# A change to a kernel

A Trainium2 kernel in raw Bass. Each change is traced through the code before it is run; then its result is given, and at the end why.

## The inputs

The reference program's inputs, by name, type and shape:

~~~text
L0_attn_x: float32 [8, 1024, 128]
L0_attn_ln_gamma: float32 [128]
L0_attn_ln_beta: float32 [128]
L0_attn_phazor_re: float32 [128]
L0_attn_phazor_im: float32 [128]
L0_attn_phazor_init_re: float32 [128]
L0_attn_phazor_init_im: float32 [128]
L0_attn_last_conv_re: float32 [128]
L0_attn_last_conv_im: float32 [128]
L0_attn_w1: float32 [128, 512]
L0_attn_b1: float32 [512]
L0_attn_w2: float32 [512, 128]
L0_attn_b2: float32 [128]
L0_ffn_router_w: float32 [8, 128]
L0_ffn_w1: float32 [8, 256, 128]
L0_ffn_b1: float32 [8, 256]
L0_ffn_w2: float32 [8, 128, 256]
L0_ffn_b2: float32 [8, 128]
~~~

## The kernel

This version passes the check below. Parts that the changes do not touch are left out, as marked.

~~~python
import concourse.bass as bass
from concourse import mybir
from contextlib import ExitStack
BATCHES, LENGTH, D = 8, 1024, 128
FF = 512
EXPERTS, EF = 8, 256
TILE = 128
TPB = LENGTH // TILE
TOKENS = BATCHES * LENGTH
HALF = 512
FC = FF // 128
EC = EF // 128
EPS = 1e-5
(GAMMA, BETA, P_RE, P_IM, INIT_RE, INIT_IM, LAST_RE, LAST_IM) = range(8)
B1 = 8
MB1 = B1 + FC
MB2 = MB1 + EXPERTS * EC
COLS = MB2 + EXPERTS
EXP_HALVINGS = 7
EXP_DEGREE = 10
EXP_LARGEST = 104.0
LARGE = 3.0e38
STEP = 32
POWERS = 10
SPARE = 8
PAIRS = [(a, b) for a in range(EXPERTS) for b in range(a + 1, EXPERTS)]
NP = len(PAIRS)
ROW = 272
REGION = TOKENS + TILE
ZERO_ROW = NP * REGION
PACK = 11
GROUP = 4
NOWHERE = 2 * ZERO_ROW
R_RES, R_PA, R_PB, R_ID = D, 2 * D, 2 * D + 1, 2 * D + 2
EARLY_BATCHES = 6
EARLY = (EARLY_BATCHES * LENGTH - NP * (TILE - 1)) // TILE
TILES = (TOKENS + NP * (TILE - 1)) // TILE
SKIPPED = 1 << 16
ROWBUFS = 3
INS = 8
OUTS = 4
RING = 4
def block_moe_kernel(nc, x, cols, w1, w2, b2, router, mw1, mw2, out):
# ... lines 44 to 48 left out
    ALU = mybir.AluOpType
    ACT = mybir.ActivationFunctionType
    AX = mybir.AxisListType.X
# ... lines 52 to 54 left out
    with ctx, nc.allow_low_precision(reason="counts of at most 64 are whole in bf16"):
        def sb(name, shape, dt=f32):
            return ctx.enter_context(nc.sbuf_tensor(name, shape, dt))
        def sem(name):
            return ctx.enter_context(nc.semaphore(name))
# ... lines 60 to 68 left out
        ident = sb("ident", [128, 128])
        h_hi = sb("h_hi", [128, LENGTH], f32r)
        h_lo = sb("h_lo", [128, LENGTH], f32r)
        mw1_c = sb("mw1_c", [128, EXPERTS * EF])
        mw2_sb = sb("mw2_sb", [128, EXPERTS * EC * D])
        b2_all = sb("b2_all", [128, EXPERTS * EF])
        work = sb("work", [128, 18, LENGTH])
        def slot(k):
            return work[:, k, :]
        def tiled(ap):
            return ap.rearrange("p (j d) -> p j d", d=D)
        in_re, in_im, out_re, out_im = slot(0), slot(1), slot(2), slot(3)
        hn, xn = tiled(slot(4)), tiled(slot(5))
        u, vr, vi = slot(6), slot(7), slot(8)
        x1, h2 = [tiled(slot(9)), tiled(slot(13))], tiled(slot(10))
        silu = [slot(11), slot(12)]
        xm_t = slot(14)
        w1_sb, w1_g = work[:, 15, 0:FF], work[:, 15, FF:2 * FF]
        mw1_sb = work[:, 16:18, :].rearrange("p a b -> p (a b)")
        diag = work[:, 9:11, :].rearrange("p a b -> p (a b)")
        diag2 = slot(11)
        ring = [mw1_sb[:, k * 2 * EF:(k + 1) * 2 * EF] for k in range(RING)]
        b2_rows, b2_lo = work[0:2, 12, 0:HALF], work[0:2, 12, HALF:LENGTH]
        b2_hi = h_hi[0:2, 0:HALF]
        b2_first = work[0:2, 13, 0:HALF]
        rows = [sb(f"rows{q}", [128, TPB, ROW]) for q in range(ROWBUFS)]
        mag = sb("mag", [128, 7])
        abs_p, decay_factor = mag[:, 3:4], mag[:, 6:7]
        inv_abs = sb("inv_abs", [128, 1])
        start_v = sb("start_v", [128, 4])
        neg_init_re = sb("neg_init_re", [128, 1])
        yk = sb("yk", [128, EXP_DEGREE])
        zz = sb("zz", [128, POWERS, 2])
        sq = sb("sq", [128, 4])
        low_high = sb("low_high", [128, 2, 2, STEP])
        prod = sb("prod", [128, 4, 2, STEP])
        stats0 = sb("stats0", [128, TPB, 6])
        stats1 = sb("stats1", [128, TPB, 6])
        stats2 = sb("stats2", [128, TPB, 6])
        mom0 = [sb(f"mom0{q}", [128, TPB, 2]) for q in range(2)]
        mom1 = sb("mom1", [128, TPB, 2])
        mom2 = sb("mom2", [128, TPB, 2])
        half_pow = sb("half_pow", [128, TPB])
# ... lines 112 to 139 left out
        before = [sb(f"before{q}", [128, NP], bf16) for q in range(2)]
# ... lines 141 to 193 left out
        sorted_dram = nc.dram_tensor("sorted_rows", (NP * REGION + TILE, ROW), f32, kind="Internal").ap()
        def bank(name, k=1):
            return ctx.enter_context(nc.psum_tensor(name, [128, k * HALF], f32))
# ... lines 197 to 217 left out
        s_vc = sem("vector_const_order")
# ... lines 219 to 225 left out
        s_tab = sem("tables_ready")
        s_wsplit = sem("weights_split")
        s_aw = sem("scalar_weight_order")
        s_whi = sem("weights_high")
# ... lines 230 to 232 left out
        s_fold = sem("bias_folded")
        s_folded = sem("folded_weights_ready")
        s_po = sem("pool_order")
        s_vo = sem("vector_order")
# ... lines 237 to 241 left out
        s_u = sem("u_ready")
        s_ui = sem("u_im_ready")
        s_vi = sem("v_im_ready")
        s_ti = sem("out_im_ready")
        s_conv = sem("conv_ready")
        s_t2 = sem("conv_turned")
# ... lines 248 to 251 left out
        s_t3 = sem("h2_turned")
        s_hi = sem("h_hi_ready")
# ... lines 254 to 290 left out
        LAST = BATCHES - 1
        def after(eng, semaphore, count):
            if count > 0:
                eng.wait_ge(semaphore, count)
        def batch_of(t, b):
            return t[:, b * TPB:(b + 1) * TPB, :]
        def tile_of(t, b, j):
            return t[:, b * TPB + j, :]
        def half(ap, h):
            return ap[:, h * HALF:(h + 1) * HALF]
        fast = [low_high[:, m, 0:1, :].to_broadcast([128, STEP, STEP]) for m in range(2)]
        slow = [low_high[:, m, 1, :].unsqueeze(2).to_broadcast([128, STEP, STEP]) for m in range(2)]
        def grid(ap):
            return ap.rearrange("p (h l) -> p h l", l=STEP)
        def live(b):
            return 0 <= b <= LAST
        def live_tile(s):
            return 0 <= s < TILES
        def xm_of(b):
            return rows[b % ROWBUFS][:, :, 0:D]
        def x2_of(b):
            return rows[b % ROWBUFS][:, :, R_RES:R_RES + D]
# ... lines 313 to 328 left out
        def both_experts(packed):
            at = (EXPERTS - 1) * EF
            return packed & at, (packed >> PACK) & at
        def tile_range(stage):
            return (0, EARLY) if stage == 0 else (EARLY, TILES)
# ... lines 334 to 373 left out
        def _(pool):
            g = nc.gpsimd
            made, ordered = [0], [0]
            def link(ins):
                made[0] += 1
                ins.then_inc(s_pc, 1)
                pool.wait_ge(s_pc, made[0])
            def then(ins):
                ins.then_inc(s_po, 1)
                ordered[0] += 1
                pool.wait_ge(s_po, ordered[0])
            g.memset(half_pow[:, :], 0.5)
            g.memset(neg_half[:, :], -0.5)
# ... lines 387 to 390 left out
            g.affine_select(out=ident[:, :], in_=ident[:, :], compare_op=ALU.not_equal, fill=1.0, base=0,
                            pattern=[[-1, 128]], channel_multiplier=1).then_inc(s_ident, 1)
            pool.wait_ge(s_par, 16)
            link(g.tensor_tensor(mag[:, 0:2], par[:, P_RE:P_RE + 2], par[:, P_RE:P_RE + 2], ALU.mult))
            link(g.tensor_tensor(mag[:, 2:3], mag[:, 0:1], mag[:, 1:2], ALU.add))
# ... lines 396 to 399 left out
            g.memset(ones_f[:, :], 1.0).then_inc(s_flat, 1)
            def decay():
                pool.wait_ge(s_mag, 1)
                y, q = mag[:, 4:5], mag[:, 5:6]
                link(g.tensor_scalar(y, abs_p, EXP_LARGEST, None, ALU.min))
# ... lines 405 to 412 left out
                for _ in range(EXP_HALVINGS):
                    link(g.tensor_scalar(q, q, 2.0, q, ALU.add, ALU.mult))
                g.tensor_scalar(decay_factor, q, 1.0, None, ALU.add).then_inc(s_decay, 1)
            def sort_constants():
                g.memset(strict[:, :], 1.0)
                g.memset(ones_b[:, :], 1.0)
                g.memset(first_n[:, :], 0.0)
                for q in range(ROWBUFS):
                    g.memset(rows[q][:, :, R_ID + 1:], 0.0)
                g.iota(token[:, :], [[TILE, BATCHES * TPB]], base=0, channel_multiplier=1)
                g.iota(spill_i[:, :], [[TILE, NP]], base=TILE, channel_multiplier=0)
                g.iota(all_i[:, :], [[TOKENS, NP]], base=0, channel_multiplier=0)
                g.memset(zeros[:, :], 0.0).then_inc(s_zeros, 1)
                g.iota(thr_i[:, :], [[TILE, BATCHES * TPB]], base=TILE, channel_multiplier=0)
                g.iota(slot_i[:, :], [[1, TILES]], base=0, channel_multiplier=0)
                g.iota(row_i[:, :], [[TILE, TILES]], base=TILE, channel_multiplier=-1)
                g.iota(base_i[:, :], [[0, 1]], base=TILE - NOWHERE, channel_multiplier=REGION)
                link(g.iota(pair_i[:, :], [[0, 1]], base=0, channel_multiplier=1))
                link(g.affine_select(out=strict[:, :], in_=strict[:, :], compare_op=ALU.is_gt, fill=0.0, base=0,
                                     pattern=[[1, 128]], channel_multiplier=-1))
                g.tensor_copy(strict_b[:, :], strict[:, :])
                g.tensor_copy(region_b[:, 0, :], all_i[:, :])
                g.tensor_copy(region_b[:, 1, :], spill_i[:, :])
                g.tensor_copy(thr[:, :], thr_i[:, :])
                g.tensor_copy(slot_n[:, :], slot_i[:, :])
                g.tensor_scalar(first_n[0:1, :], slot_i[0:1, :], float(TILE), float(NOWHERE), ALU.mult, ALU.add)
                g.tensor_copy(row_n[:, :], row_i[:, :])
                g.tensor_copy(base_t[:, :], base_i[:, :])
                g.tensor_copy(pair_t[:, :], pair_i[:, :]).then_inc(s_const, 1)
            def x0_scales(b):
                pool.wait_ge(s_x0m, b + 1)
                after(pool, s_sc0, b)
                after(pool, s_hn, b - 1)
                after(pool, s_xn, b - 1)
                var = mom0[b % 2][:, :, 1]
                g.tensor_tensor(var_eps[:, 0, :], var, eps[:, :], ALU.add)
                g.tensor_tensor(tmp[:, 2, :], mom0[b % 2][:, :, 0], neg_one[:, :], ALU.mult)
                then(g.tensor_scalar(var_eps[:, 1, :], var, 1.0 + EPS, EPS * EPS, ALU.mult, ALU.add))
                then(g.tensor_tensor(scale0[b % 2][:, :, :].rearrange("p a b -> p (a b)"),
                                     var_eps[:, :, :].rearrange("p a b -> p (a b)"), neg_half[:, :], ALU.pow))
                g.tensor_tensor(shift0[b % 2][:, :, :], tmp[:, 2:3, :].to_broadcast([128, 2, TPB]), scale0[b % 2][:, :, :],
                                ALU.mult).then_inc(s_sc0, 1)
            def x1_scales(b):
                pool.wait_ge(s_x1m, b + 1)
                after(pool, s_h2, b)
                g.tensor_tensor(tmp[:, 0, :], mom1[:, :, 0], neg_one[:, :], ALU.mult)
                then(g.tensor_tensor(tmp[:, 1, :], mom1[:, :, 1], eps[:, :], ALU.add))
                then(g.tensor_tensor(scale1[:, :], tmp[:, 1, :], neg_half[:, 0:TPB], ALU.pow))
                g.tensor_tensor(shift1[:, :], tmp[:, 0, :], scale1[:, :], ALU.mult).then_inc(s_sc1, 1)
            def x2_scales(b):
                pool.wait_ge(s_x2m, b + 1)
                after(pool, s_xm, b)
                g.tensor_tensor(tmp[:, 6, :], mom2[:, :, 0], neg_one[:, :], ALU.mult)
                then(g.tensor_tensor(tmp[:, 7, :], mom2[:, :, 1], eps[:, :], ALU.add))
                then(g.tensor_tensor(scale2[:, :], tmp[:, 7, :], neg_half[:, 0:TPB], ALU.pow))
                g.tensor_tensor(shift2[:, :], tmp[:, 6, :], scale2[:, :], ALU.mult).then_inc(s_sc2, 1)
            def sort_rows(b, tiles):
                if tiles[0] == 0:
                    pool.wait_ge(s_pos, b + 1)
                    pool.wait_ge(s_prob, b + 1)
                    pool.wait_ge(s_xm, b + 1)
                for j in tiles:
                    g.indirect_dma_start(sorted_dram, bass.IndirectOffsetOnAxis(pos[b % 2][:, j:j + 1], 0),
                                         rows[b % ROWBUFS][:, j, :], None).then_inc(s_sort[b], 16)
            def iteration(i):
                b0, b1, b2, b3, chosen_b = i - 1, i + 1, i + 2, i + 3, i - 2
                if live(b1):
                    x1_scales(b1)
                if live(b0):
                    x2_scales(b0)
                if live(b3):
                    x0_scales(b3)
                if live(chosen_b):
                    sort_rows(chosen_b, range(TPB))
            decay()
            x0_scales(0)
            x0_scales(1)
            sort_constants()
            x1_scales(0)
            x0_scales(2)
            for i in range(LAST + 1):
                iteration(i)
            def store(s):
                pool.wait_ge(s_o, s + 1)
                k = s % OUTS
                g.indirect_dma_start(out_rows, bass.IndirectOffsetOnAxis(out_id[k][:, :], 0), result[k][:, :], None,
                                     bounds_check=TOKENS - 1, oob_is_err=False).then_inc(s_put[k], 16)
            x2_scales(LAST)
            for s in range(TILES + 1):
                if live_tile(s - 1):
                    store(s - 1)
                if Tail.positions_sixth <= s < Tail.positions_sixth + 4:
                    k = 2 * (s - Tail.positions_sixth)
                    sort_rows(LAST - 1, range(k, k + 2))
                if Tail.positions < s <= Tail.positions + TPB:
                    k = s - Tail.positions - 1
                    sort_rows(LAST, range(k, k + 1))
        @block.scalar
        def _(a):
            s_ = nc.scalar
            a.wait_ge(s_par, 16)
            def load_table(function, k):
                s_.activation(spare_a[:, k:k + 1], par[:, BETA:BETA + 1], function)
            load_table(ACT.Silu, 0)
            def silu_act(b, c):
                for h in range(2):
                    k = b * 2 * FC + 2 * c + h
                    a.wait_ge(s_up, k + 1)
                    after(a, s_dn, b * FC + (c - 1))
                    s_.activation(half(silu[c % 2], h), up_p[k % 3][:, :], ACT.Silu, bias=b1_all[:, c:c + 1])\
                        .then_inc(s_silu, 1)
            def conv_input(b):
                a.wait_ge(s_t1, b + 1)
                after(a, s_ui, b)
                s_.activation(u, turn_p[:, :], ACT.Identity, bias=par[:, BETA:BETA + 1],
                              scale=par[:, GAMMA:GAMMA + 1]).then_inc(s_u, 1)
            def x1_norm(b):
                a.wait_ge(s_sc1, b + 1)
                after(a, s_t3, b)
                for j in range(TPB):
                    last = s_.activation(h2[:, j, :], x1[b % 2][:, j, :], ACT.Identity, bias=shift1[:, j:j + 1],
                                         scale=scale1[:, j:j + 1])
                last.then_inc(s_h2, 1)
            def high(b):
                a.wait_ge(s_t3, b + 1)
                after(a, s_up, b * 2 * FC)
                s_.activation(h_hi[:, :], turn_p[:, :], ACT.Copy).then_inc(s_hi, 1)
            def x0_norm(b):
                a.wait_ge(s_sc0, b + 1)
                after(a, s_t1, b)
                for j in range(TPB):
                    last = s_.activation(hn[:, j, :], tile_of(resid, b, j), ACT.Identity,
                                         bias=shift0[b % 2][:, 1, j:j + 1], scale=scale0[b % 2][:, 1, j:j + 1])
                last.then_inc(s_hn, 1)
            def x0_plain_norm(b):
                after(a, s_x1, b)
                for j in range(TPB):
                    last = s_.activation(xn[:, j, :], tile_of(resid, b, j), ACT.Identity,
                                         bias=shift0[b % 2][:, 0, j:j + 1], scale=scale0[b % 2][:, 0, j:j + 1])
                last.then_inc(s_xn, 1)
            def x2_norm(b):
                a.wait_ge(s_sc2, b + 1)
                for j in range(TPB):
                    last = s_.activation(xm_of(b)[:, j, :], x2_of(b)[:, j, :], ACT.Identity, bias=shift2[:, j:j + 1],
                                         scale=scale2[:, j:j + 1])
                last.then_inc(s_xm, 1)
            def xm_copy(b):
                a.wait_ge(s_t4, b + 1)
                after(a, s_rt, b)
                s_.activation(xm_t, turn_p[:, :], ACT.Copy).then_inc(s_xmt, 1)
            def probabilities(b):
                q = rows[b % ROWBUFS]
                a.wait_ge(s_gap, b + 1)
                s_.activation(th[:, :, :], gap[:, :, :], ACT.Tanh).then_inc(s_tanh, 1)
                a.wait_ge(s_tanh, b + 1)
                s_.activation(q[:, :, R_PA:R_PA + 1], th[:, :, :], ACT.Identity, bias=half_pow[:, 0:1], scale=0.5)
                s_.activation(q[:, :, R_PB:R_PB + 1], th[:, :, :], ACT.Identity, bias=half_pow[:, 0:1], scale=-0.5)\
                    .then_inc(s_prob, 1)
            def iteration(i):
                b0, b1, b2, b3, chosen_b = i - 1, i + 1, i + 2, i + 3, i - 2
                if live(i):
                    silu_act(i, 0)
                    silu_act(i, 1)
                if live(b2):
                    conv_input(b2)
                if live(b1):
                    x1_norm(b1)
                if live(i):
                    silu_act(i, 2)
                if live(chosen_b):
                    probabilities(chosen_b)
                if live(b0):
                    x2_norm(b0)
                    xm_copy(b0)
                if live(i):
                    silu_act(i, 3)
                if live(b1):
                    high(b1)
                if live(b2):
                    x0_plain_norm(b2)
                if live(b3):
                    x0_norm(b3)
            def bias_diagonals():
                a.wait_ge(s_flat, 1)
                s_.activation(centre_f[:, :], ident[:, :], ACT.Identity, bias=neg_mean[:, :])
                for k in range(EXPERTS * EC):
                    s_.activation(diag[:, k * 128:(k + 1) * 128], ident[:, :], ACT.Copy,
                                  scale=par[:, MB1 + k:MB1 + k + 1])
                for e in range(EXPERTS):
                    last = s_.activation(diag2[:, e * D:(e + 1) * D], ident[:, :], ACT.Copy,
                                         scale=par[:, MB2 + e:MB2 + e + 1])
                last.then_inc(s_diag, 1)
            def folded_copies():
                for k in range(4):
                    a.wait_ge(s_fold, k + 1)
                    s_.activation(half(mw1_c, k), (up_p + [route_p])[k][:, :], ACT.Copy).then_inc(s_folded, 1)
                for k in range(2):
                    a.wait_ge(s_fold, 4 + k + 1)
                    rows_of = b2_all[:, k * 4 * EF:(k + 1) * 4 * EF].rearrange("p (e f) -> p e f", f=EF)
                    s_.activation(rows_of[:, :, 0:D], up_p[k][:, :].rearrange("p (e d) -> p e d", d=D), ACT.Copy)\
                        .then_inc(s_folded, 1)
# ... lines 614 to 625 left out
            s_.activation(in_re, out_re, ACT.Copy, scale=par[:, INIT_RE:INIT_RE + 1])
            s_.activation(vi, out_re, ACT.Copy, scale=par[:, INIT_IM:INIT_IM + 1]).then_inc(s_ire, 1)
            x0_norm(1)
            x0_plain_norm(0)
# ... lines 630 to 639 left out
            def x_copy(s):
                a.wait_ge(s_xt, s + 1)
                after(a, s_mid, s - 1)
                s_.activation(xt[s % 2][:, :], xt_p, ACT.Identity, bias=one_col[:, :]).then_inc(s_xs, 1)
            def gelu(s):
                a.wait_ge(s_mid, s + 1)
                after(a, s_y, s - 1)
                s_.activation(hid_t[s % 2][:, :], mid_p[s % 2][:, :], ACT.Gelu).then_inc(s_gelu, 1)
            def weights(s):
                if s == 0:
                    a.wait_ge(s_table, 1)
                    a.wait_ge(s_folded, 4)
                if s == EARLY:
                    a.wait_ge(s_table, 2)
                if s % GROUP == 0:
                    n = min(GROUP, TILES - s)
                    a.load(packed_a[s // GROUP % 2][0:n], table[32:33, s:s + n])
                at = both_experts(a.snap(packed_a[s // GROUP % 2][s % GROUP]))
                after(a, s_mid, s - RING + 1)
                for k in range(2):
                    last = s_.activation(ring[s % RING][:, k * EF:(k + 1) * EF], mw1_c[:, bass.ds(at[k], EF)], ACT.Copy)
                last.then_inc(s_rw, 1)
# ... lines 662 to 677 left out
        def _(pe):
            t = nc.tensor
            def turned(src, done):
                for j in range(TPB):
                    last = t.transpose(turn_p[:, j * TILE:(j + 1) * TILE], src(j), ident[:, :])
                last.then_inc(done, 1)
            def mlp_up(b, c):
                if c == 0:
                    pe.wait_ge(s_lo, b + 1)
                k = slice(c * 128, (c + 1) * 128)
                for h in range(2):
                    n = b * 2 * FC + 2 * c + h
                    after(pe, s_silu, n - 2)
                    dst = up_p[n % 3][:, :]
                    t.matmul(dst, w1_hi[:, k], half(h_lo, h), start=True, stop=False)
                    t.matmul(dst, w1_hi[:, k], half(h_hi, h), start=False, stop=False)
                    t.matmul(dst, w1_lo[:, k], half(h_hi, h), start=False, stop=True).then_inc(s_up, 1)
# ... lines 695 to 708 left out
            def conv_turn(b):
                pe.wait_ge(s_conv, b + 1)
                if b == 0:
                    pe.wait_ge(s_u, 2)
                after(pe, s_lo, b)
                turned(lambda j: vi[:, j * TILE:(j + 1) * TILE], s_t2)
            def hn_turn(b):
                pe.wait_ge(s_hn, b + 1)
                if b == 1:
                    pe.wait_ge(s_u, 1)
                else:
                    after(pe, s_x1, b)
                turned(lambda j: hn[:, j, :], s_t1)
            def h2_turn(b):
                pe.wait_ge(s_h2, b + 1)
                if live(b + 1):
                    pe.wait_ge(s_u, b + 2)
                after(pe, s_xmt, b - 1)
                turned(lambda j: h2[:, j, :], s_t3)
            def xm_turn(b):
                pe.wait_ge(s_xm, b + 1)
                if live(b + 3):
                    pe.wait_ge(s_u, b + 4)
                if b == LAST:
                    pe.wait_ge(s_table, 1)
                turned(lambda j: xm_of(b)[:, j, :], s_t4)
            def route(b):
                pe.wait_ge(s_xmt, b + 1)
                after(pe, s_pos, b)
                for j in range(TPB):
                    last = t.matmul(logit_p[:, j, :], xm_t[:, j * TILE:(j + 1) * TILE], router_sb[:, :],
                                    start=True, stop=True)
                last.then_inc(s_rt, 1)
# ... lines 742 to 758 left out
            def tile_counts(stage):
                b = EARLY_BATCHES if stage == 0 else BATCHES
                pe.wait_ge(s_chosen, b)
                if stage == 0:
                    pe.wait_ge(s_xmt, b - 1)
                else:
                    pe.wait_ge(s_xmt, BATCHES)
                t.matmul(count_p, before[b % 2][:, :], ones_b[:, 0:1], start=True, stop=True)\
                    .then_inc(s_tc, 1)
            def tile_sums(stage):
                pe.wait_ge(s_tn, stage + 1)
                t.matmul(sum_p, strict[0:NP, 0:NP], n_tiles[:, :], start=True, stop=True).then_inc(s_ts, 1)
            def tile_facts(stage):
                pe.wait_ge(s_tf, stage + 1)
                n = tile_range(stage)[1] - tile_range(stage)[0]
                t.matmul(fact_p[:, 0:n], facts[:, :], inside[:, 0:n], start=True, stop=True)
                t.matmul(valid_p[:, 0:n], valid_b[:, :], inside[:, 0:n], start=True, stop=True).then_inc(s_tp, 1)
            def iteration(i):
                b0, b1, b2, chosen_b = i - 1, i + 1, i + 2, i - 2
                early = i == 0
                if early:
                    mlp_up(i, 0)
                if live(b1):
                    conv_turn(b1)
                if live(i):
                    if not early:
                        mlp_up(i, 0)
                    mlp_up(i, 1)
                if live(b2):
                    hn_turn(b2)
                if live(i):
                    mlp_down(i, 0)
                    mlp_up(i, 2)
                if live(chosen_b):
                    place(chosen_b)
                    if chosen_b == EARLY_BATCHES - 1:
                        tile_counts(0)
                if live(i):
                    mlp_down(i, 1)
                    if chosen_b == EARLY_BATCHES - 1:
                        tile_sums(0)
                if live(b0):
                    if chosen_b == EARLY_BATCHES - 1:
                        tile_facts(0)
                        pe.wait_ge(s_table, 1)
                    xm_turn(b0)
                if live(i):
                    mlp_up(i, 3)
                if live(b1):
                    h2_turn(b1)
                if live(i):
                    mlp_down(i, 2)
                if live(b0):
                    route(b0)
                if live(i):
                    mlp_down(i, 3)
# ... lines 815 to 824 left out
            for k in range(4):
                dst = (up_p + [route_p])[k][:, :]
                t.matmul(dst, centre_f[:, :], half(mw1_sb, k), start=True, stop=False)
                t.matmul(dst, mean_f[:, :], half(diag, k), start=False, stop=True).then_inc(s_fold, 1)
            hn_turn(1)
            for k in range(2):
                pe.wait_ge(s_folded, k + 1)
                t.matmul(up_p[k][:, :], ones_f[:, :], half(diag2, k), start=True, stop=True).then_inc(s_fold, 1)
            conv_turn(0)
            h2_turn(0)
            pe.wait_ge(s_wsplit, 1)
            pe.wait_ge(s_b1, 1)
            pe.wait_ge(s_folded, 6)
            for i in range(0, LAST + 1):
                iteration(i)
            def tile_up(s):
                pe.wait_ge(s_xs, s + 1)
                pe.wait_ge(s_rw, s + 1)
                if s < 2:
                    pe.wait_ge(s_silu, BATCHES * 2 * FC)
                after(pe, s_gelu, s - 1)
                for c in range(2 * EC):
                    last = t.matmul(mid_p[s % 2][:, c * TILE:(c + 1) * TILE], ring[s % RING][:, c * 128:(c + 1) * 128],
                                    xt[s % 2][:, :], start=True, stop=True)
                last.then_inc(s_mid, 1)
            def tile_turn(s):
                pe.wait_ge(s_in[s % INS], 16 * (s // INS + 1))
                if s == 0:
                    pe.wait_ge(s_x2, BATCHES)
                after(pe, s_xs, s)
                t.transpose(xt_p, tin[s % INS][:, 0:D], ident[:, :]).then_inc(s_xt, 1)
            def tile_down(s, a_at, b_at):
                pe.wait_ge(s_gelu, s + 1)
                after(pe, s_o, s - 1)
                for c in range(2 * EC):
                    e = c // EC
                    at = (a_at, b_at)[e] + (c % EC) * D
                    last = t.matmul(y_p[s % 2][:, e * D:(e + 1) * D], hid_t[s % 2][:, c * 128:(c + 1) * 128],
                                    mw2_sb[:, bass.ds(at, D)], start=c % EC == 0, stop=c % EC == EC - 1,
                                    skip_group_check=True)
                last.then_inc(s_y, 1)
            def experts_of(s):
                if s == 0:
                    pe.wait_ge(s_table, 1)
                if s == EARLY:
                    pe.wait_ge(s_table, 2)
                if s % GROUP == 0:
                    n = min(GROUP, TILES - s)
                    pe.load(packed_pe[s // GROUP % 2][0:n], table[32:33, s:s + n])
                return both_experts(pe.snap(packed_pe[s // GROUP % 2][s % GROUP]))
# ... lines 875 to 901 left out
        def _(v):
            d = nc.vector
            made, taken, ordered, chose, tabled = [0], [0], [0], [0], [0]
            def link(ins, meanwhile=None):
                made[0] += 1
                ins.then_inc(s_vc, 1)
                if meanwhile is not None:
                    meanwhile()
                v.wait_ge(s_vc, made[0])
            def mark(ins):
                ins.then_inc(s_vo, 1)
                ordered[0] += 1
                return ordered[0]
            def then(ins):
                v.wait_ge(s_vo, mark(ins))
            def chain(ins):
                ins.then_inc(s_tv, 1)
                chose[0] += 1
                v.wait_ge(s_tv, chose[0])
            def chain_t(ins):
                ins.then_inc(s_tv2, 1)
                tabled[0] += 1
                v.wait_ge(s_tv2, tabled[0])
            def take_wait():
                taken[0] += 1
                k = taken[0] % SPARE
                d.memset(spare_v[:, k:k + 1], 0.0)
            def statistics(src, stats, tiles=range(TPB)):
                take_wait()
                for j in tiles:
                    last = d.bn_stats(stats[:, j, :], src(j))
                return last
            def aggregates(stats, mom, done):
                take_wait()
                for j in range(TPB):
                    last = d.bn_aggr(mom[:, j, :], stats[:, j, :])
                last.then_inc(done, 1)
            def moments(src, stats, mom, done):
                then(statistics(src, stats))
                aggregates(stats, mom, done)
            def x2_sum(b):
                v.wait_ge(s_dn, (b + 1) * FC)
                if live(b - ROWBUFS):
                    v.wait_ge(s_sort[b - ROWBUFS], 16 * TPB)
                d.tensor_tensor(x2_of(b), tiled(down_p[:, :]), batch_of(resid, b), ALU.add).then_inc(s_x2, 1)
            def x2_stats(b):
                v.wait_ge(s_x2, b + 1)
                after(v, s_sc2, b)
                moments(lambda j: x2_of(b)[:, j, :], stats2, mom2, s_x2m)
            def x1_sum(b):
                v.wait_ge(s_t2, b + 1)
                v.wait_ge(s_xn, b + 1)
                after(v, s_h2, b - 1)
                if b == 0:
                    v.wait_ge(s_fold, 4)
                d.tensor_tensor(x1[b % 2], xn, tiled(turn_p[:, :]), ALU.add).then_inc(s_x1, 1)
                v.wait_ge(s_x1, b + 1)
                after(v, s_sc1, b)
                moments(lambda j: x1[b % 2][:, j, :], stats1, mom1, s_x1m)
            def x_statistics(b):
                v.wait_ge(s_x, b * 16 + 16)
                after(v, s_x0m, b)
                return mark(statistics(lambda j: tile_of(resid, b, j), stats0))
            def x_moments(b, counted):
                v.wait_ge(s_vo, counted)
                after(v, s_sc0, b - 1)
                aggregates(stats0, mom0[b % 2], s_x0m)
            def rotate_re(b):
                v.wait_ge(s_u, b + 1)
                after(v, s_conv, b)
                return mark(d.tensor_tensor(vr, u, in_re, ALU.mult))
            def rotate_im(b):
                after(v, s_t2, b)
                d.tensor_tensor(vi, u, in_im, ALU.mult).then_inc(s_ui, 1)
            def scans(b, rotated):
                decay = decay_factor.to_broadcast([128, LENGTH])
                v.wait_ge(s_vo, rotated)
                then(d.tensor_tensor_scan(vr, decay, vr, start_v[:, 0:1], ALU.mult, ALU.add))
                v.wait_ge(s_ui, b + 1)
                d.tensor_tensor_scan(vi, decay, vi, start_v[:, 1:2], ALU.mult, ALU.add).then_inc(s_vi, 1)
                then(d.tensor_tensor(vr, vr, out_re, ALU.mult))
                v.wait_ge(s_vi, b + 1)
                d.tensor_tensor(vi, vi, out_im, ALU.mult).then_inc(s_ti, 1)
            def convolution(b):
                v.wait_ge(s_ti, b + 1)
                d.tensor_tensor(vi, vr, vi, ALU.subtract).then_inc(s_conv, 1)
            def low(b):
                v.wait_ge(s_hi, b + 1)
                d.tensor_tensor(h_lo[:, :], turn_p[:, :], h_hi[:, :].bitcast(f32), ALU.subtract).then_inc(s_lo, 1)
            def wide(ap, n=EXPERTS):
                return ap.to_broadcast([128, TPB, n])
            def choose(b):
                v.wait_ge(s_rt, b + 1)
                chain(d.tensor_reduce(best[:, :, :], logit_p, AX, ALU.max))
                chain(d.tensor_tensor(scored[:, :, :], logit_p, wide(best[:, :, :]), ALU.is_equal))
                chain(d.tensor_tensor(scored[:, :, :], scored[:, :, :], wide(order[:, :, :]), ALU.mult))
                chain(d.tensor_reduce(pick1[:, :, :], scored[:, :, :], AX, ALU.max))
                chain(d.tensor_tensor(first[:, :, :], scored[:, :, :], wide(pick1[:, :, :]), ALU.is_equal))
                chain(d.scalar_tensor_tensor(out=masked[:, :, :], in0=first[:, :, :], scalar=-LARGE, in1=logit_p,
                                             op0=ALU.mult, op1=ALU.add))
                chain(d.tensor_reduce(runner[:, :, :], masked[:, :, :], AX, ALU.max))
# ... lines 1003 to 1014 left out
                if b == 0:
                    d.tensor_copy(before[1][:, :], in_batch[:, :]).then_inc(s_chosen, 1)
                else:
                    if b == LAST:
                        v.wait_ge(s_tc, 1)
                    d.tensor_tensor(before[(b + 1) % 2][:, :], before[b % 2][:, :], in_batch[:, :], ALU.add)\
                        .then_inc(s_chosen, 1)
            def positions(b):
                v.wait_ge(s_place, b + 1)
                chain(d.tensor_tensor(placed[:, :, :], place_p, chosen[:, :, :], ALU.mult))
                d.tensor_copy(rows[b % ROWBUFS][:, :, R_ID:R_ID + 1].bitcast(u32), batch_of2(token, b))
                if live(b - 2):
                    v.wait_ge(s_sort[b - 2], 16 * TPB)
                d.tensor_reduce(pos[b % 2][:, :].unsqueeze(2), placed[:, :, :], AX, ALU.add).then_inc(s_pos, 1)
            def batch_of2(ap, b):
                return ap[:, b * TPB:(b + 1) * TPB].unsqueeze(2)
            def pair_facts():
                v.wait_ge(s_const, 1)
                chain_t(d.tensor_scalar(run_cmp[:, :], run_start[:, :], pair_t[:, :], None, ALU.is_le))
                d.tensor_reduce(ab_sum[:, 0:1], run_cmp[:, :], AX, ALU.add)
                chain_t(d.tensor_tensor(run_cmp[:, :], run_cmp[:, :], run_weight[:, :], ALU.mult))
                chain_t(d.tensor_reduce(ab_sum[:, 1:2], run_cmp[:, :], AX, ALU.add))
                chain_t(d.tensor_tensor(ab_sum[:, 1:2], ab_sum[:, 1:2], pair_t[:, :], ALU.add))
                chain_t(d.tensor_scalar(ab_sum[:, 1:2], ab_sum[:, 1:2], float(EF << PACK), float(EF << PACK),
                                        ALU.mult, ALU.add))
                d.scalar_tensor_tensor(out=facts[:, 32:33], in0=ab_sum[:, 0:1], scalar=float(EF), in1=ab_sum[:, 1:2],
                                       op0=ALU.mult, op1=ALU.add)
            def tile_numbers(stage):
                v.wait_ge(s_tc, stage + 1)
                chain_t(d.tensor_copy(cnt[:, :], count_p))
                chain_t(d.tensor_scalar(reached[:, :], thr[:, :], 0.0 if stage == 0 else 1.0 - TILE, cnt[:, :],
                                        ALU.add, ALU.is_le))
                if stage == 0:
                    d.tensor_reduce(n_tiles[:, :], reached[:, :], AX, ALU.add).then_inc(s_tn, 1)
                else:
                    chain_t(d.tensor_reduce(n_tiles[:, :], reached[:, :], AX, ALU.add))
                    d.tensor_tensor(n_tiles[:, :], n_tiles[:, :], used[:, :], ALU.subtract).then_inc(s_tn, 1)
                v.wait_ge(s_tn, stage + 1)
            def tile_windows(stage):
                n = tile_range(stage)[1] - tile_range(stage)[0]
                v.wait_ge(s_ts, stage + 1)
                chain_t(d.tensor_copy(low_n[:, :], sum_p))
                if stage == 0:
                    chain_t(d.tensor_scalar(used[:, :], low_n[:, :], -1.0, float(EARLY), ALU.mult, ALU.add))
                    chain_t(d.tensor_scalar(used[:, :], used[:, :], 0.0, n_tiles[:, :], ALU.max, ALU.min))
                    chain_t(d.tensor_scalar(shift_n[:, :], low_n[:, :], -1.0, None, ALU.mult))
                else:
                    chain_t(d.tensor_tensor(shift_n[:, :], used[:, :], low_n[:, :], ALU.subtract))
                chain_t(d.tensor_tensor(high_n[:, :], low_n[:, :], n_tiles[:, :], ALU.add))
                d.tensor_scalar(facts[:, 0:1], shift_n[:, :], float(TILE), base_t[:, :], ALU.mult, ALU.add)
                chain_t(d.scalar_tensor_tensor(out=valid[:, :], in0=shift_n[:, :], scalar=-float(TILE), in1=cnt[:, :],
                                               op0=ALU.mult, op1=ALU.add))
                d.tensor_copy(valid_b[:, :], valid[:, :].to_broadcast([NP, 128]))
                chain_t(d.tensor_scalar(above[:, 0:n], slot_n[:, 0:n], low_n[:, :], None, ALU.is_ge))
                d.scalar_tensor_tensor(out=inside[:, 0:n], in0=slot_n[:, 0:n], scalar=high_n[:, :], in1=above[:, 0:n],
                                       op0=ALU.is_lt, op1=ALU.mult).then_inc(s_tf, 1)
            def tile_table(stage):
                low_s, high_s = tile_range(stage)
                n = high_s - low_s
                v.wait_ge(s_tp, stage + 1)
                d.tensor_tensor(fact_n[:, 0:n], fact_p[:, 0:n], first_n[:, 0:n], ALU.add)
                d.tensor_tensor(back_n[:, 0:n], valid_p[0:1, 0:n], row_n[0:1, 0:n], ALU.subtract)
                chain_t(d.tensor_tensor(beyond[:, 0:n], valid_p[:, 0:n], row_n[:, 0:n], ALU.is_lt))
                chain_t(d.scalar_tensor_tensor(out=fact_n[0:1, 0:n], in0=back_n[:, 0:n], scalar=0.0, in1=fact_n[0:1, 0:n],
                                               op0=ALU.min, op1=ALU.add))
                d.tensor_scalar(table[0:1, low_s:high_s], fact_n[0:1, 0:n], float(ZERO_ROW), None, ALU.min)
                d.tensor_copy(table[32:33, low_s:high_s], fact_n[32:33, 0:n])
                d.tensor_scalar(mask[:, low_s:high_s], beyond[:, 0:n], float(SKIPPED), None, ALU.mult)\
                    .then_inc(s_table, 1)
                v.wait_ge(s_table, stage + 1)
            def iteration(i):
                b0, b1, b2, b4, chosen_b = i - 1, i + 1, i + 2, i + 4, i - 2
                if live(b0):
                    x2_sum(b0)
                if live(b1):
                    x1_sum(b1)
                if live(b0):
                    x2_stats(b0)
                if live(chosen_b):
                    choose(chosen_b)
                if live(b4):
                    counted = x_statistics(b4)
                if live(b2):
                    rotated = rotate_re(b2)
                    rotate_im(b2)
                if live(b4):
                    x_moments(b4, counted)
                if live(chosen_b):
                    positions(chosen_b)
                if live(b2):
                    scans(b2, rotated)
                if chosen_b == EARLY_BATCHES - 1:
                    tile_numbers(0)
                    tile_windows(0)
                    tile_table(0)
                if live(b1):
                    low(b1)
                if live(b2):
                    convolution(b2)
            def weights():
                v.wait_ge(s_whi, 1)
                link(d.tensor_tensor(b2_lo, b2_rows, b2_hi.bitcast(f32), ALU.subtract))
                d.scalar_tensor_tensor(out=b2_hi_lo[:, :], in0=b2_lo, scalar=ident[0:2, 1:2], in1=b2_first,
                                       op0=ALU.mult, op1=ALU.add)
                d.tensor_tensor(w1_lo[:, :], w1_g, w1_hi[:, :].bitcast(f32), ALU.subtract).then_inc(s_wsplit, 1)
                v.wait_ge(s_b1raw, 1)
                d.tensor_tensor(b1_all[:, :], down_p[:, 0:FC], par[:, B1:B1 + FC], ALU.add).then_inc(s_b1, 1)
            def tables(early):
                v.wait_ge(s_mag, 1)
                link(d.reciprocal(inv_abs[:, :], abs_p))
                link(d.tensor_scalar(zz[:, 0, :], par[:, P_RE:P_RE + 2], inv_abs[:, :], None, ALU.mult))
                for k in range(1, POWERS):
                    d.tensor_tensor(sq[:, 0:2], zz[:, k - 1, :], zz[:, k - 1, :], ALU.mult)
                    last = d.tensor_tensor(sq[:, 2:3], zz[:, k - 1, 0:1], zz[:, k - 1, 1:2], ALU.mult)
                    link(last, lambda: early(k))
                    d.tensor_tensor(zz[:, k, 0:1], sq[:, 0:1], sq[:, 1:2], ALU.subtract)
                    link(d.tensor_scalar(zz[:, k, 1:2], sq[:, 2:3], 2.0, None, ALU.mult))
                    if k % 2 == 0 or k == POWERS - 1:
                        link(d.tensor_tensor(sq[:, 0:2], zz[:, k, :], zz[:, k, :], ALU.mult))
                        link(d.tensor_tensor(sq[:, 3:4], sq[:, 0:1], sq[:, 1:2], ALU.add))
                        link(d.tensor_scalar(sq[:, 3:4], sq[:, 3:4], -0.5, 1.5, ALU.mult, ALU.add))
                        link(d.tensor_scalar(zz[:, k, :], zz[:, k, :], sq[:, 3:4], None, ALU.mult))
                link(d.tensor_scalar(start_v[:, 0:2], par[:, LAST_RE:LAST_RE + 2], zz[:, 0, 0:1], None, ALU.mult))
                link(d.tensor_scalar(start_v[:, 2:4], par[:, LAST_RE:LAST_RE + 2], zz[:, 0, 1:2], None, ALU.mult))
                d.tensor_tensor(start_v[:, 0:1], start_v[:, 0:1], start_v[:, 3:4], ALU.subtract)
                d.tensor_tensor(start_v[:, 1:2], start_v[:, 1:2], start_v[:, 2:3], ALU.add)
                re, im = low_high[:, 0, :, :], low_high[:, 1, :, :]
                d.memset(re[:, :, 0:1], 1.0)
                link(d.memset(im[:, :, 0:1], 0.0))
                d.tensor_scalar(neg_init_re[:, :], par[:, INIT_RE:INIT_RE + 1], -1.0, None, ALU.mult)
                n, k = 1, 0
                while n < STEP:
                    z_re = zz[:, k::POWERS // 2, 0:1].to_broadcast([128, 2, n])
                    z_im = zz[:, k::POWERS // 2, 1:2].to_broadcast([128, 2, n])
                    p = [prod[:, m, :, 0:n] for m in range(4)]
                    d.tensor_tensor(p[0], re[:, :, 0:n], z_re, ALU.mult)
                    d.tensor_tensor(p[1], im[:, :, 0:n], z_im, ALU.mult)
                    d.tensor_tensor(p[2], re[:, :, 0:n], z_im, ALU.mult)
                    link(d.tensor_tensor(p[3], im[:, :, 0:n], z_re, ALU.mult))
                    d.tensor_tensor(re[:, :, n:2 * n], p[0], p[1], ALU.subtract)
                    last = d.tensor_tensor(im[:, :, n:2 * n], p[2], p[3], ALU.add)
                    n, k = 2 * n, k + 1
                    if n < STEP:
                        link(last)
                link(last)
                d.tensor_tensor(grid(out_re), slow[0], fast[0], ALU.mult)
                link(d.tensor_tensor(grid(vr), slow[1], fast[1], ALU.mult))
                d.tensor_tensor(out_re, out_re, vr, ALU.subtract).then_inc(s_ore, 1)
                d.tensor_tensor(grid(out_im), slow[0], fast[1], ALU.mult)
                link(d.tensor_tensor(grid(in_im), slow[1], fast[0], ALU.mult))
                link(d.tensor_tensor(out_im, out_im, in_im, ALU.add))
                v.wait_ge(s_ire, 1)
                d.scalar_tensor_tensor(out=in_im, in0=out_im, scalar=neg_init_re[:, :], in1=vi,
                                       op0=ALU.mult, op1=ALU.add)
                d.scalar_tensor_tensor(out=in_re, in0=out_im, scalar=par[:, INIT_IM:INIT_IM + 1], in1=in_re,
                                       op0=ALU.mult, op1=ALU.add).then_inc(s_tab, 1)
            def first_moments(k):
                if k == 2:
# ... lines 1173 to 1179 left out
                if k == 2 + TPB // 2:
                    v.wait_ge(s_vo, 1)
                    aggregates(stats0, mom0[0], s_x0m)
                if k == POWERS - 1:
                    x_moments(1, x_statistics(1))
            def flat_constants():
                for e in range(EXPERTS):
                    d.memset(order[:, :, e:e + 1], float(2 ** (EXPERTS - 1 - e)))
                for k, (p, q) in enumerate(PAIRS):
                    d.memset(pair_code[:, :, k:k + 1], float(2 ** (EXPERTS - 1 - p) + 2 ** (EXPERTS - 1 - q)))
                for k in range(1, EXPERTS - 1):
                    d.memset(run_start[:, k - 1:k], float(PAIRS.index((k, k + 1))))
                    d.memset(run_weight[:, k - 1:k], float(k + 1 - EXPERTS))
                link(d.memset(facts[:, :], 0.0))
            flat_constants()
            v.wait_ge(s_par, 16)
            tables(first_moments)
            v.wait_ge(s_decay, 1)
            v.wait_ge(s_tab, 1)
            rotated = rotate_re(0)
            rotate_im(0)
            scans(0, rotated)
            weights()
            convolution(0)
            rotated = rotate_re(1)
            x1_sum(0)
            rotate_im(1)
            x_moments(2, x_statistics(2))
            scans(1, rotated)
            low(0)
            convolution(1)
            x_moments(3, x_statistics(3))
            iteration(0)
            pair_facts()
            for i in range(1, LAST + 1):
                iteration(i)
            def experts_of(s):
                if s == EARLY:
                    v.wait_ge(s_table, 2)
                if s % GROUP == 0:
                    n = min(GROUP, TILES - s)
                    v.load(packed_v[s // GROUP % 2][0:n], table[32:33, s:s + n])
                return both_experts(v.snap(packed_v[s // GROUP % 2][s % GROUP]))
            def part(s, e):
                return tin[s % INS][:, (R_PA, R_PB)[e]:(R_PA, R_PB)[e] + 1]
            def first_bias(s):
                at[s] = experts_of(s)
                v.wait_ge(s_in[s % INS], 16 * (s // INS + 1))
                after(v, s_o, s - 1)
                d.scalar_tensor_tensor(out=biased[s % 2][:, :], in0=b2_all[:, bass.ds(at[s][0], D)], scalar=part(s, 0),
                                       in1=tin[s % INS][:, R_RES:R_RES + D], op0=ALU.mult, op1=ALU.add)\
                    .then_inc(s_b0, 1)
            def second_bias(s):
                v.wait_ge(s_b0, s + 1)
                d.scalar_tensor_tensor(out=biased[s % 2][:, :], in0=b2_all[:, bass.ds(at.pop(s)[1], D)],
                                       scalar=part(s, 1), in1=biased[s % 2][:, :], op0=ALU.mult, op1=ALU.add)\
                    .then_inc(s_b9, 1)
                after(v, s_put[s % OUTS], 16 * (s // OUTS))
                d.tensor_tensor(out_id[s % OUTS][:, :], tin[s % INS][:, R_ID:R_ID + 1].bitcast(u32), mask[:, s:s + 1],
                                ALU.bitwise_or)
            def first_expert(s):
                v.wait_ge(s_y, s + 1)
                v.wait_ge(s_b9, s + 1)
                d.scalar_tensor_tensor(out=biased[s % 2][:, :], in0=y_p[s % 2][:, 0:D], scalar=part(s, 0),
                                       in1=biased[s % 2][:, :], op0=ALU.mult, op1=ALU.add).then_inc(s_o1, 1)
            def second_expert(s):
                v.wait_ge(s_o1, s + 1)
                d.scalar_tensor_tensor(out=result[s % OUTS][:, :], in0=y_p[s % 2][:, D:2 * D], scalar=part(s, 1),
                                       in1=biased[s % 2][:, :], op0=ALU.mult, op1=ALU.add).then_inc(s_o, 1)
# ... lines 1249 to 1276 left out
def kernel(**inputs):
# ... lines 1278 to 1287 left out
    arrays = {
# ... lines 1289 to 1292 left out
        "b2": np.tile(p[a + "b2"], (2, HALF // D)),
# ... lines 1294 to 1299 left out
    args = [nc.dram_tensor(k, v.shape, mybir.dt.from_np(v.dtype), kind="ExternalInput").ap()
            for k, v in arrays.items()]
    args.append(nc.dram_tensor("out", (BATCHES, LENGTH, D), mybir.dt.float32, kind="ExternalOutput").ap())
# ... lines 1303 to 1305 left out
~~~

## The check

Each version is built for the chip and then run in the instruction-level simulator with its race detector on. The run must end, and the outputs must be finite and agree with the reference within bounds. A version can fail by a data race, a semaphore race, a deadlock, NaN or inf, wrong values, a read of memory that it has not written, or a refusal by the build. The simulator fills memory that was never written with NaN and refuses most reads of bytes that still belong to an earlier tile.

## Change 1, to the kernel above

~~~diff
--- before.py
+++ after.py
@@ -87,6 +87,7 @@
         mw1_sb = work[:, 16:18, :].rearrange("p a b -> p (a b)")
         diag = work[:, 9:11, :].rearrange("p a b -> p (a b)")
         diag2 = slot(11)
+        spare_rotated = slot(11), slot(14)
         ring = [mw1_sb[:, k * 2 * EF:(k + 1) * 2 * EF] for k in range(RING)]
         b2_rows, b2_lo = work[0:2, 12, 0:HALF], work[0:2, 12, HALF:LENGTH]
         b2_hi = h_hi[0:2, 0:HALF]
@@ -488,6 +489,11 @@
             x0_scales(0)
             x0_scales(1)
             sort_constants()
+            pool.wait_ge(s_u, 2)
+            pool.wait_ge(s_tab, 1)
+            g.tensor_tensor(spare_rotated[1], u, in_im, ALU.mult)
+            pool.wait_ge(s_fold, 6)
+            g.tensor_tensor(spare_rotated[0], u, in_re, ALU.mult).then_inc(s_ui, 1)
             x1_scales(0)
             x0_scales(2)
             for i in range(LAST + 1):
@@ -975,10 +981,16 @@
                 d.tensor_tensor(vi, u, in_im, ALU.mult).then_inc(s_ui, 1)
             def scans(b, rotated):
                 decay = decay_factor.to_broadcast([128, LENGTH])
-                v.wait_ge(s_vo, rotated)
-                then(d.tensor_tensor_scan(vr, decay, vr, start_v[:, 0:1], ALU.mult, ALU.add))
+                if rotated:
+                    v.wait_ge(s_vo, rotated)
+                else:
+                    after(v, s_conv, b)
+                    after(v, s_t2, b)
+                    v.wait_ge(s_ui, b + 1)
+                re, im = (vr, vi) if rotated else spare_rotated
+                then(d.tensor_tensor_scan(vr, decay, re, start_v[:, 0:1], ALU.mult, ALU.add))
                 v.wait_ge(s_ui, b + 1)
-                d.tensor_tensor_scan(vi, decay, vi, start_v[:, 1:2], ALU.mult, ALU.add).then_inc(s_vi, 1)
+                d.tensor_tensor_scan(vi, decay, im, start_v[:, 1:2], ALU.mult, ALU.add).then_inc(s_vi, 1)
                 then(d.tensor_tensor(vr, vr, out_re, ALU.mult))
                 v.wait_ge(s_vi, b + 1)
                 d.tensor_tensor(vi, vi, out_im, ALU.mult).then_inc(s_ti, 1)
@@ -1104,6 +1116,7 @@
                 if live(b2):
                     scans(b2, rotated)
                 if chosen_b == EARLY_BATCHES - 1:
+                    pair_facts()
                     tile_numbers(0)
                     tile_windows(0)
                     tile_table(0)
@@ -1199,18 +1212,15 @@
             rotated = rotate_re(0)
             rotate_im(0)
             scans(0, rotated)
+            convolution(0)
+            x_moments(2, x_statistics(2))
+            x1_sum(0)
             weights()
-            convolution(0)
-            rotated = rotate_re(1)
-            x1_sum(0)
-            rotate_im(1)
-            x_moments(2, x_statistics(2))
-            scans(1, rotated)
+            scans(1, None)
             low(0)
             convolution(1)
             x_moments(3, x_statistics(3))
             iteration(0)
-            pair_facts()
             for i in range(1, LAST + 1):
                 iteration(i)
             def experts_of(s):
~~~

### Trace

1. The diff in order.
- Hunk 1 adds the name `spare_rotated = slot(11), slot(14)`. Slot 11 is also `silu[0]` and `diag2`; slot 14 is also `xm_t`.
- Hunk 2 adds Pool waits on `s_u` 2, `s_tab` 1 and `s_fold` 6, two products of `u` into slots 14 and 11, and an increment of `s_ui`.
- Hunk 3 gives `scans` a branch for `rotated=None`, touching `vr`, `vi`, `s_conv`, `s_t2` and `s_ui`.
- Hunk 4 calls `pair_facts()` inside `iteration`, at `chosen_b == 5`.
- Hunk 5 reorders the Vector prologue. `convolution(0)`, the batch 2 moments and `x1_sum(0)` now precede `weights()`; `rotate_re(1)` and `rotate_im(1)` go, and the early `pair_facts()` goes.

2. Are the new Pool operands legal? `u` (slot 6), `in_re`, `in_im` and both destinations are f32 SBUF views of [128, 1024]. The Trainium skill bars GpSimd from PSUM only, and no PSUM appears. No space is added, since both names are views of `work`.

3. Who writes the Pool inputs? `in_im` and then `in_re` are finished by Vector, and the later one carries `.then_inc(s_tab, 1)`. The skill's vector page describes a pipeline with the queue in strict FIFO, so `s_tab` 1 covers both. `u` for batch 1 comes from `conv_input(1)`, counted by `s_u` 2. That call sits in left-out Scalar lines, but its body is printed.

4. Can `u` be overwritten early? `conv_input(2)` has `after(a, s_ui, b)`, so it needs `s_ui` 2. Vector gives 1 in `rotate_im(0)`; Pool gives the second on its slot 11 product. Does that cover the slot 14 product too? Each Q7 core works its share of one instruction before starting the next, and completion needs all eight, so the second's completion implies the first's. The two products share no written bytes, so cross-core staleness does not arise. Closed.

5. Two engines now increment `s_ui`. Could the wait for 1 in `scans(0)` be met by Pool's increment? Pool first waits for `s_u` 2, whose `conv_input(1)` waited for `s_ui` 1 from Vector. Pool's increment is therefore always second. The third is `rotate_im(2)`, on Vector after `scans(1, None)` waited for 2. The order is fixed.

6. Slot 11: `bias_diagonals` writes `diag2`, and PE reads it in folds 5 and 6. `pool.wait_ge(s_fold, 6)` precedes the slot 11 product. The next writer is `silu_act(0, 0)`, behind `s_up` 1, behind `pe.wait_ge(s_lo, 1)`, behind `low(0)`, which Vector issues after `scans(1, None)` has waited on `s_vo`. Slot 14's next writer is `xm_copy(0)` in Scalar iteration 1, later still. Both are covered.

7. `scans(1, None)`: `vr` was last read by `convolution(0)`, closed by `after(v, s_conv, 1)`. `vi` was last read by `conv_turn(0)`, closed by `after(v, s_t2, 1)`. The inputs are closed by `s_ui` 2. For the other calls `rotated` is at least 1, so truthy, and behaviour stays as before. The Python assignment picks a pair either way.

8. Does the new Pool position deadlock? Pool holds `x1_scales(0)` until `s_u` 2 and `s_fold` 6. Before the change Vector waited for `s_u` 2 in `rotate_re(1)` before `x1_sum(0)`, so `conv_input(1)` must already precede `x1_norm(0)` on Scalar. `conv_turn(0)` follows folds 5 and 6 on PE and feeds `x1_sum(0)`, so those too already preceded `s_sc1`. `s_tab` depends on the Scalar `s_ire` writes, not on later Pool work. No cycle shows.

9. Moved moments: `x_statistics(2)` waits `s_x` 48 and `s_x0m` 2; `x_moments(2)` waits `s_sc0` 1 before rewriting `mom0[0]`. Those were its waits before as well. The load issue lines are left out, so the position of the batch 2 load is not checked.

10. `pair_facts()` at `chosen_b == 5` writes `facts[:, 32:33]` ahead of `tile_windows`, whose `s_tf` increment on the same queue is what PE waits for before reading `facts`. The zeroing of `facts` is linked in `flat_constants`. `chain_t` counts at issue, so its targets follow the new order. Nothing opens here.

11. Now `weights()`. Its first instruction is `link(d.tensor_tensor(b2_lo, b2_rows, b2_hi.bitcast(f32), ALU.subtract))`, where `b2_hi = h_hi[0:2, 0:HALF]`. Who next writes `h_hi`? `high(0)` does: `s_.activation(h_hi[:, :], turn_p[:, :], ACT.Copy)`, over all 1024 columns, partitions 0 and 1 included.

12. What orders that write after the read? `high(0)` waits `s_t3` 1; `after(a, s_up, 0)` emits nothing. `s_t3` 1 comes from `h2_turn(0)`, which waits `s_h2` 1 and `s_u` 2. `s_h2` 1 comes from `x1_norm(0)`, which waits `s_sc1` 1. That comes from `x1_scales(0)`, which waits `s_x1m` 1 and now `s_u`, `s_tab` and `s_fold`. `s_x1m` 1 comes from the aggregates of `x1_sum(0)`.

13. Before the change `weights()` stood ahead of `x1_sum(0)`, and its `link` waited for the subtraction to complete. The chain in step 12 therefore ran through the read. Now `x1_sum(0)` increments `s_x1m` first, and Vector may then still be in the subtraction while Pool, Scalar and PE run on to `high(0)`.

14. Could another signal close it? `pe.wait_ge(s_wsplit, 1)` stands after `h2_turn(0)` on PE, so it guards `mlp_up(0, 0)`, not `s_t3`. `s_b1` is waited in the same place. `s_ui` 2 and `s_fold` 6 do not depend on `weights()`. `s_x0m` 3 was moved ahead of `weights()` too. Scalar lines 630 to 639 are left out; no printed Scalar wait names `s_wsplit` or `s_b1`. So a Vector read and a Scalar write of the same SBUF bytes have no order in the printed lines.

15. Other bytes of `weights()`: `b2_lo` in slot 12 is next written by `silu_act(0, 1)`, behind `s_lo`; `b2_first` in slot 13 by `x1_sum(1)`, on Vector after waits. `down_p` is rewritten by `mlp_down`, after `pe.wait_ge(s_b1, 1)`. Only `h_hi` is open.

16. Weighing: the Pool products, the `s_ui` counts and `pair_facts` hold. The moved `weights()` loses the only visible order between its `b2_hi` read and `high(0)`. By timing the read would usually win, so values would probably come out right, but the race detector should report unordered access to `h_hi`. The remaining doubt is a wait in the left-out Scalar lines. The forecast is a data race.

Verdict before the run: it fails with a data race (chance of passing: 17 in 100).

### Result

The version failed with a data race.

~~~text
RaceCondition: Single-core race (core 0)
WRITE(h_hi) without proper synchronization with prior op READ(h_hi) which is DVE instruction #233, but this WRITE is only synchronized with DVE instructions through #232.
Prior Instruction I-10174 : DVE TensorTensor wait:S[weights_high]>=1 out=[dt.float32@work_set+12800:[[18432, 2], [1, 512]]] in=[dt.float32@work_set+12288:[[18432, 2], [1, 512]], dt.float32@h_hi_set:[[1024, 2], [1, 512]]] op=AluOpType.subtract  update:S[vector_const_order]++1
Current Instruction I-1849 : ACT Activation wait:S[h2_turned]>=1 out=[dt.float32r@h_hi_set:[[1024, 128], [1, 1024]]] in=[dt.float32@turn_p_set:[[1024, 128], [1, 1024]], 0, 1, 0] func=ActivationFunctionType.Copy  update:S[h_hi_ready]++1
~~~

## Trying a fix

Steps 11 to 14 found this: READ(`h_hi`), DVE #233, is the `b2_lo` subtraction; the unordered WRITE is `high(0)`, synchronized only through #232. The repair must make `high(0)` wait past that read; waiting for `s_wsplit` 1 does, and keeps `x1_sum(0)` early.

~~~diff
--- before.py
+++ after.py
@@ -542,4 +542,6 @@
             def high(b):
                 a.wait_ge(s_t3, b + 1)
+                if b == 0:
+                    a.wait_ge(s_wsplit, 1)
                 after(a, s_up, b * 2 * FC)
                 s_.activation(h_hi[:, :], turn_p[:, :], ACT.Copy).then_inc(s_hi, 1)
~~~

Vector links the `b2_lo` subtraction before issuing the instruction that increments `s_wsplit`, so count 1 implies the read has finished. The new risk is deadlock: Vector needs `s_whi` first. The earlier order placed `weights()` ahead of `x1_sum(0)`, hence ahead of `high(0)`, so `s_whi` cannot depend on `high(0)`. A second fault hidden by the first, perhaps from a left-out use of slot 14, remains possible but seems less likely than a pass. Chance of passing: 86 in 100.

The patched version passed the check.

The pass confirms that waiting for `s_wsplit` 1 closes the race without a deadlock; the patched version was not run on a chip. It cures the fault. `high(0)` gives up overlap with `weights()` through the `w1_lo` subtraction, somewhat more than the read needs. Calling `weights()` before `x1_sum(0)` would also mend it, but would give up that part of the reordering. The forecast's doubt about slot 14 rested on left-out lines; the check raised nothing there.

## Why change 1 failed

The rule comes from the code: one compute engine's read must lie in the chain of waits before another engine's overwrite. Before the change, `weights()` ran ahead of `x1_sum(0)` and `link` waited for its subtraction, so the signals leading to `high(0)` carried the read. The Trainium skill's architecture page calls unsynchronised concurrent access to the same memory a real hazard, so a chip could read overwritten bias rows; that was not run.

The trace in hindsight. The forecast was right, and steps 11 to 14 decided it. The result settles step 14's doubt about the left-out Scalar lines: no wait there covered the read. Step 9 rested on left-out load lines. Step 3 names the wrong page for its ground: the strict FIFO of the Vector queue is stated on the TensorE page, not the vector page, and its conclusion on `s_tab` stands. Step 16's view that the read would usually win was a guess, and no run tested it. The patched version keeps the Pool products and the `s_ui` counts of steps 3 to 8, and its pass in the simulator raised nothing against them.

To carry over. When a block is moved later on one engine's queue, list every buffer it reads, aliases such as `b2_hi` on `h_hi` included, and trace the next writer's waits back to see whether they still pass through those reads.
